# A change to a kernel

A Trainium2 kernel in raw Bass. Each change is traced through the code before it is run; then its result is given, and at the end why.

## The inputs

From the reference program:

~~~python
kernel_name = 'mk_xattn_ffn_d2_seqx_r8_e258b0'
~~~

The reference program's inputs, by name, type and shape:

~~~text
x: float32 [4, 256, 256]
ctx_1024: float32 [4, 256, 128]
fside_BxS2xS2_0: float32 [4, 256, 256]
L0_xattn_Wq: float32 [128, 128]
L0_xattn_bq: float32 [128]
L0_xattn_Wk: float32 [128, 128]
L0_xattn_bk: float32 [128]
L0_ffn_w_fc: float32 [1024, 256]
L0_ffn_w_proj: float32 [256, 1024]
L1_ffn_Wq: float32 [256, 512]
L1_ffn_keys: float32 [4, 128, 2, 64]
L1_ffn_e_down: float32 [2048, 256]
L1_ffn_e_up: float32 [2048, 256]
~~~

## The kernel

This version passes the check below. Parts that the changes do not touch are left out, as marked.

~~~python
from contextlib import ExitStack
import concourse.bass as bass
import numpy as np
from concourse import mybir
ALU = mybir.AluOpType
ACT = mybir.ActivationFunctionType
F32 = mybir.dt.float32
F32R = mybir.dt.float32r
BF16 = mybir.dt.bfloat16
U32 = mybir.dt.uint32
AX = mybir.AxisListType
P = 128
MAGIC = 12582912.0
LN_EPS = 1e-5
SQ_EPS = 1e-6
SQ_MAX = 127.0
TB_BLOCK = 64
TB_MAX = 15.0
TB_FLOOR = 1e-8
SHRINKS = [float(np.float32(s)) for s in np.linspace(0.4, 1.0, 16)]
SHRINK_STEP = 0.04
STEPS = [round(s / SHRINK_STEP) for s in SHRINKS]
MAGIC_BF = 192.0
NOT_BEST = 9.0
def build(nc, x, ctx_1024, fside, wq0, bq0, wk0, bk0, w_fc, w_proj, wq1, keys, e_down, e_up, out):
    B, S, D = x.shape
    C = ctx_1024.shape[2]
    HID = w_fc.shape[0]
    H, NK, _, DK = keys.shape
    E = e_down.shape[0]
    K = 8
    NT = B * S // P
    TPB = S // P
    EROWS = E // NK
    NS = len(SHRINKS)
    CH = 1024
    NBLK = CH // TB_BLOCK
    NCH = 2 * HID * D // P // CH
    NU = NCH * NS
    DEEP = 4
    QF_LATE = 24
    ctx = ExitStack()
    with ctx:
        def sb(name, shape, dt=F32):
            return ctx.enter_context(nc.sbuf_tensor(name, shape, dt))
        def sem(name):
            return ctx.enter_context(nc.semaphore(name))
        X = sb("X", [P, NT, D])
        CTX = sb("CTX", [P, NT, C])
        GUW = sb("GUW", [P, NT, D])
        ctxT = sb("ctxT", [P, B * S])
        XN = sb("XN", [P, NT, D])
        with nc.sbuf_tensor("QP", [P, 2, 2, CH], F32R) as QP:
            pass
        EU = sb("EU", [P, EROWS, D])
        EDT = sb("EDT", [P, 2, E])
# ... lines 57 to 74 left out
        ARENA = 33 * 1024
        arena = sb("arena", [P, ARENA])
        def cut(at, n, dt=F32):
            v = arena[:, at:at + n]
            return v if dt == F32 else v.bitcast(dt)
        KI = 1024
        W = cut(0, 4 * KI)
# ... lines 82 to 93 left out
        ED = cut(24 * KI, 4 * KI).rearrange("p (e d) -> p e d", e=EROWS)
        KY = cut(28 * KI, 512).rearrange("p (h c) -> p h c", h=H)
# ... lines 96 to 103 left out
        def cset(at, n, dt=F32):
            return arena[:, 25 * KI:33 * KI].rearrange("p (s n) -> p s n", s=2)[:, :, at:at + n] if dt == F32 else \
                arena[:, 25 * KI:33 * KI].bitcast(dt).rearrange("p (s n) -> p s n", s=2)[:, :, 2 * at:2 * at + 2 * n]
# ... lines 107 to 120 left out
        G = cut(0, 8 * KI).rearrange("p (s e t) -> p s e t", s=2, e=EROWS)
        PR = cut(8 * KI, 4 * KI).rearrange("p (s e t) -> p s e t", s=2, e=EROWS)
# ... lines 123 to 161 left out
        pair = [ctx.enter_context(nc.psum_tensor(f"pair{i}", [P, 1024], F32)) for i in range(4)]
        bank = [pair[i // 2][:, i % 2 * 512:i % 2 * 512 + 512] for i in range(8)]
        def bk2(i):
            return bank[i][:, :].rearrange("p (a n) -> p a n", a=2)
# ... lines 166 to 171 left out
        GW_BANK = (6, 7, 0, 1)
# ... lines 173 to 179 left out
        s = {n: sem("s_" + n) for n in names}
        block = ctx.enter_context(nc.Block())
        DVE_WEIGHS = NT // 2
        DVE_ROUNDS = 2
        def cbank(b):
            return 7 if b == 1 else 6
        W_UNIT = {27: 0, 42: 1, 58: 2}
        FFN1_UNIT = {29 + 2 * i: i for i in range(16)}
        def qf(g):
            return (qf_early if g < QF_LATE else qf_late)[:, g % DEEP]
        def on_act(g):
            return 0 < g < NU and g % 2 == 1
        @block.sync
        def _(sp):
            def load_w_fc(c):
                sp.dma_start(W[:, c * CH:c * CH + CH].rearrange("p (n d) -> p n d", d=D),
                             w_fc[c * HID // 2:(c + 1) * HID // 2, :].rearrange("(n p) d -> p n d", p=P)
                             ).then_inc(ld[f"wfc{c}"], 16)
            load_w_fc(0)
            sp.dma_start(CTX[:, :, :], ctx_1024.rearrange("b (n p) c -> p (b n) c", p=P)).then_inc(ld["ctx"], 16)
            sp.dma_start(W0[:, 0, :], wq0).then_inc(ld["w0"], 16)
            sp.dma_start(W0[:, 1, :], wk0).then_inc(ld["w0"], 16)
            sp.dma_start(bq[:, :], bq0.rearrange("(p o) -> p o", o=1)).then_inc(ld["b0"], 16)
            sp.dma_start(bk[:, :], bk0.rearrange("(p o) -> p o", o=1)).then_inc(ld["b0"], 16)
            sp.dma_start(X[:, :, :], x.rearrange("b (n p) d -> p (b n) d", p=P)).then_inc(ld["x"], 16)
            sp.dma_start(KY, keys.rearrange("h k a d -> k h (a d)")).then_inc(ld["keys"], 16)
            load_w_fc(1)
            sp.dma_start(ED, e_down.rearrange("(n p) d -> p n d", p=P)).then_inc(ld["ed"], 16)
            sp.dma_start(W[:, 2 * CH:4 * CH].rearrange("p (n d) -> p n d", d=HID),
                         w_proj.rearrange("(n p) d -> p n d", p=P)).then_inc(ld["wproj"], 16)
            sp.dma_start(GUW[:, :, :], fside.rearrange("b (n p) d -> p (b n) d", p=P)).then_inc(ld["guw"], 16)
            sp.dma_start(WQ1[:, :, :], wq1.rearrange("(n p) c -> p n c", p=P)).then_inc(ld["wq1"], 16)
            sp.wait_ge(s["reduced"], NU)
            sp.dma_start(EU[:, :, :], e_up.rearrange("(n p) d -> p n d", p=P)).then_inc(ld["eu"], 16)
            ov = out.rearrange("b (n p) d -> (b n) p d", p=P)
            for t in range(NT):
                sp.wait_ge(s["d_y"], t + 1)
                sp.dma_start(ov[t], yo[:, t % 2, :]).then_inc(s[f"stored{t % 2}"], 16)
            for i in range(2):
                sp.wait_ge(s[f"stored{i}"], 16 * (NT // 2))
        @block.gpsimd
        def _(pool):
            n = [0]
            def link(ins):
                n[0] += 1
                ins.then_inc(s_pool, 1)
                pool.wait_ge(s_pool, n[0])
            link(pool.memset(ident[:, :], 0.0))
            link(pool.affine_select(out=ident[:, :], in_=ident[:, :], compare_op=ALU.not_equal, fill=1.0, base=0,
                                    pattern=[[-1, P]], channel_multiplier=1))
            pool.tensor_copy(identb[:, :], ident[:, :])
            pool.tensor_scalar(nidentr[:, :], ident[:, :], -1.0, None, ALU.mult)
            pool.memset(ones[:, :], 1.0)
            pool.memset(nmagic[:, :], -MAGIC)
            pool.memset(magic[:, :], MAGIC)
            pool.memset(magic_bf[:, :], MAGIC_BF)
            for j in range(NS):
                last = pool.memset(stab[:, 0, j:j + 1], SHRINKS[j])
            link(last)
            for q in range(4):
                link(pool.memset(slot16[32 * q:32 * q + 32, :], 16.0 * q))
            link(pool.iota(iota8[:, 0, :], pattern=[[1, K]], base=0, channel_multiplier=0,
                           allow_small_or_imprecise_dtypes=True))
            pool.memset(lneps[:, :], LN_EPS).then_inc(s_const, 1)
            def square_hidden(i):
                m, half = i // 2, i % 2
                pool.wait_ge(s["f1_e"], i + 1)
                pool.tensor_tensor(h2T[:, m, half * 512:half * 512 + 512], hr[:, i % 2, :], hr[:, i % 2, :],
                                   ALU.mult).then_inc(s["hsq"], 1)
            def split(c):
                pool.wait_ge(s["part1"], c + 1)
                pool.tensor_tensor(QP[:, c % 2, 1, :], qu[:, c % 2, :], QP[:, c % 2, 0, :].bitcast(F32), ALU.subtract
                                   ).then_inc(s["part2"], 1)
            for g in range(NU):
                pool.wait_ge(s["squared"], g + 1)
                if g >= DEEP:
                    pool.wait_ge(s["reduced"], g - DEEP + 1)
                if g == QF_LATE:
                    pool.wait_ge(s["edT_t"], EROWS // 2)
                sq = qd[:, g % 2, :].rearrange("p (b n) -> p b n", b=NBLK)
                pool.tensor_tensor(qf(g), sq[:, :, 0:32], sq[:, :, 32:64], ALU.add).then_inc(s["folded"], 1)
                if g % NS == 12 and g // NS + 1 < NCH:
                    split(g // NS + 1)
                if g - 2 in FFN1_UNIT:
                    square_hidden(FFN1_UNIT[g - 2])
            pool.wait_ge(s["x2"], B)
            pool.iota(iotaJ, pattern=[[1, 64], [0, 32]], base=0, channel_multiplier=0,
                      allow_small_or_imprecise_dtypes=True)
            pool.iota(iotaI, pattern=[[1, P], [0, 32]], base=0, channel_multiplier=0,
                      allow_small_or_imprecise_dtypes=True).then_inc(s_const, 1)
            pool.wait_ge(s_const, 2)
            def ranks(t):
                pool.wait_ge(s["d_simread"], t + 1)
                if t:
                    pool.wait_ge(s["d_packed"], t)
                pool.tensor_copy(i12f[:, :, :, :].rearrange("p a h k -> p h a k"), i12[:, :, :, :]
                                 ).then_inc(s["d_ranks"], 1)
            def coefficient_parts(t):
                pool.wait_ge(s["d_final"], t + 1)
                pv = pack[:, :, :].rearrange("p f (h k) -> p f h k", h=H)
                link(pool.tensor_scalar(coef[:, :, :], fin[:, :, :], 0.0, None, ALU.max))
                link(pool.tensor_copy(pv[:, 2], coef[:, :, :]))
                link(pool.tensor_tensor(cres[:, :, :], coef[:, :, :], pv[:, 2], ALU.subtract))
                link(pool.tensor_copy(pv[:, 3], cres[:, :, :]))
                pool.tensor_tensor(pv[:, 4], cres[:, :, :], pv[:, 3], ALU.subtract).then_inc(s["d_parts"], 1)
            def third_one_hots(t):
                pool.wait_ge(s["d_mask"], t + 1)
                if t:
                    pool.wait_ge(s["d_c_t"], 4 * t)
                pool.tensor_tensor(wc[:, 2], msk, packT[:, t % 2, 4, :].unsqueeze(1).to_broadcast([P, 64, 32]),
                                   ALU.mult).then_inc(s["d_onehot_p"], 1)
            def weigh(t):
                b, i = t // 2, t % 2
                pool.wait_ge(s["d_g_e"], 8 * b + 8)
                gv = G[:, b % 2, :, i * P:i * P + P].rearrange("p e (s g) -> p e s g", s=4)
                pv = PR[:, i, :, :].rearrange("p e (s g) -> p e s g", s=4)
                for q in range(4):
                    pool.wait_ge(s["d_c_e"], 4 * t + q + 1)
                    w = pv[:, :, :, 8 * q:8 * q + 8]
                    pool.tensor_tensor(w, w, gv[:, :, :, 8 * q:8 * q + 8], ALU.mult).then_inc(s["d_weighed"], 1)
            for t in range(NT):
                if 0 < t <= DVE_WEIGHS:
                    weigh(t - 1)
                ranks(t)
                coefficient_parts(t)
                third_one_hots(t)
        @block.tensor
        def _(pe):
            def t4(dst, src, idn):
                for k in range(2):
                    for n in range(2):
                        last = pe.transpose(dst[:, k, n * P:n * P + P], src[:, n, k * P:k * P + P], idn)
                return last
            pe.wait_ge(s_const, 1)
            pe.wait_ge(ld["ctx"], 16)
            for i in range(2):
                for n in range(4):
                    last = pe.transpose(bank[1 + i][:, n * P:n * P + P], CTX[:, 4 * i + n, :], ident[:, :])
                last.then_inc(s["ctxT_t"], 1)
            pe.wait_ge(ld["w0"], 32)
            for w in range(2):
                last = pe.transpose(bank[0][:, w * P:w * P + P], W0[:, w, :], ident[:, :])
            last.then_inc(s["w0T_t"], 1)
            def keys_transposed():
                pe.wait_ge(ld["keys"], 16)
                for h in range(H):
                    last = pe.transpose(bank[3][:, h * P:h * P + P], KY[:, h, :], ident[:, :])
                last.then_inc(s["keyT_t"], 1)
            def attention_inputs(w):
                pe.wait_ge(s["w0T_e"], 1)
                pe.wait_ge(s["ctxT_e"], 2)
                if w:
                    pe.wait_ge(s["keyT_e"], 1)
                for half in range(2):
                    pe.matmul(bank[2 * w + half][:, :], W0[:, 2 + w, :], ctxT[:, half * 512:half * 512 + 512],
                              start=True, stop=True).then_inc(s["qk_t"], 1)
            def energy(b):
                pe.wait_ge(s["qk_e"], 4)
                for n in range(2):
                    at = b * S + n * P
                    last = pe.matmul(bk2(b)[:, n, :], qkT[:, 0, at:at + P], qkT[:, 1, b * S:b * S + S],
                                     start=True, stop=True)
                last.then_inc(s["energy_t"], 1)
            def x_transposed(b):
                pe.wait_ge(s["ln1"], b + 1)
                pe.wait_ge(s["probs_exp"], b + 1)
                t4(bk2(b), XN[:, 2 * b:2 * b + 2, :], ident[:, :]).then_inc(s["xT_t"], 1)
            def probs_transposed(b):
                pe.wait_ge(s["probs"], b + 1)
                pe.wait_ge(s["xT_e"], b + 1)
                t4(bk2(b), att[:, 2 * b:2 * b + 2, :], ident[:, :]).then_inc(s["attT_t"], 1)
            def attend(b):
                pe.wait_ge(s["attT_e"], b + 1)
                for n in range(2):
                    for k in range(2):
                        at = b * S + n * P
                        last = pe.matmul(bk2(b)[:, n, :], xnT[:, k, at:at + P], attT[:, 2 * b + k, :],
                                         start=(k == 0), stop=(k == 1))
                last.then_inc(s["attn_t"], 1)
            def gate_weights_transposed(b):
                pe.wait_ge(ld["guw"], 16)
                t4(bk2(GW_BANK[b]), GUW[:, 2 * b:2 * b + 2, :], ident[:, :]).then_inc(s["guwT_t"], 1)
            def x1_transposed(b):
                pe.wait_ge(s["edT_e"], b + 5)
                pe.wait_ge(s["ln2"], b + 1)
                t4(bk2(b), XN[:, 2 * b:2 * b + 2, :], ident[:, :]).then_inc(s["x2T_t"], 1)
            def e_down_transposed(i):
                pe.wait_ge(ld["ed"], 16)
                if i < 4:
                    pe.wait_ge(s["x1"], i + 1)
                else:
                    pe.wait_ge(s["edT_e"], i - 3)
                t4(bk2(i % 4), ED[:, 2 * i:2 * i + 2, :], ident[:, :]).then_inc(s["edT_t"], 1)
            def w_transposed(c):
                pe.wait_ge(s["wquant"], c + 1)
                for i in range(2):
                    if c == 0:
                        pe.wait_ge(s["x2T_e"], i + 1)
                    else:
                        pe.wait_ge(s["wT_e"], 2 * c - 1 + i)
                    if c < 2:
                        src = W[:, c * CH + i * 512:c * CH + i * 512 + 512].rearrange("p (n d) -> p n d", n=2)
                        t4(bk2(i), src, ident[:, :]).then_inc(s["wT_t"], 1)
                    else:
                        for k in range(4):
                            at = c * CH + (4 * i + k) * P
                            last = pe.transpose(bank[i][:, k * P:k * P + P], W[:, at:at + P], ident[:, :])
                        last.then_inc(s["wT_t"], 1)
            def ffn1(i):
                m, half = i // 2, i % 2
                pe.wait_ge(s["wT_e"], 2 if i < 8 else 4)
                if i < 2:
                    pe.wait_ge(s["x2T_e"], B)
                else:
                    pe.wait_ge(s["f1_e"], i - 1)
                for k in range(2):
                    last = pe.matmul(bank[2 + i % 2], W1T[:, k, m * P:m * P + P],
                                     xnT[:, k, half * 512:half * 512 + 512], start=(k == 0), stop=(k == 1))
                last.then_inc(s["f1_t"], 1)
            for g in range(NU):
                c, j = g // NS, g % NS
                pe.wait_ge(s["part2"], c + 1)
# ... lines 402 to 437 left out
            def ffn2(b, o, tiles=range(TPB)):
                pe.wait_ge(s["squared"], NU)
                for n in tiles:
                    at = b * S + n * P
                    for k in range(HID // P):
                        last = pe.matmul(bk2(F2_BANK[b])[:, n, o * P:o * P + P], h2T[:, k, at:at + P],
                                         W2T[:, k, o * P:o * P + P], start=(k == 0), stop=(k == HID // P - 1))
                return last
# ... lines 446 to 454 left out
            def c_x_transposed(b):
                pe.wait_ge(s["ln3"], b + 1)
                if b < 2:
                    pe.wait_ge(s["guwT_e"], b + 1)
                else:
                    pe.wait_ge(s["x3"], b - 1)
                    pe.wait_ge(s["d_xT_e"], b)
                t4(bk2(cbank(b)), XN[:, 2 * b:2 * b + 2, :], ident[:, :]).then_inc(s["c_xT_t"], 1)
            def c_factors(b):
                pe.wait_ge(s["c_diag"], b + 1)
                for k in range(2):
                    for r in range(2):
                        last = pe.matmul(bk2(cbank(b))[:, r, k * P:k * P + P], ones[:, :], dg[:, b % 2, k, r, :],
                                         start=True, stop=True)
                last.then_inc(s["c_bc_t"], 1)
            def c_quantised_transposed(b):
                pe.wait_ge(s["c_quant"], b + 1)
                pe.wait_ge(s["c_wsb"], b + 1)
                qv = bank[cbank(b)].bitcast(BF16).rearrange("p (w k t) -> p w k t", w=2, k=2)
                for w in range(2):
                    last = t4(qv[:, w], xwq[:, b % 2, w], identb[:, :])
                last.then_inc(s["c_qT_t"], 1)
            def c_row_scales(b):
                pe.wait_ge(s["c_dw"], b + 1)
                for k in range(2):
                    last = pe.matmul(bank[cbank(b)][:, k * P:k * P + P], ones[:, :], dw[:, b % 2, k, :],
                                     start=True, stop=True)
                last.then_inc(s["c_ws_t"], 1)
            def c_first(b):
                pe.wait_ge(s["c_qT_e"], b + 1)
                for n in range(2):
                    for k in range(2):
                        last = pe.matmul(bk2(cbank(b))[:, n, :], xwT[:, b % 2, 0, k, n * P:n * P + P],
                                         xwT[:, b % 2, 1, k, :], start=(k == 0), stop=(k == 1))
                last.then_inc(s["c_h_t"], 1)
            def c_a_transposed(b):
                pe.wait_ge(s["c_a"], b + 1)
                for n in range(2):
                    last = pe.transpose(bank[cbank(b)][:, n * P:n * P + P], av[:, b % 2, n, :], ident[:, :])
                last.then_inc(s["c_aT_t"], 1)
            def c_factors2(b):
                pe.wait_ge(s["c_diag2"], b + 1)
                for r in range(2):
                    last = pe.matmul(bank[cbank(b)][:, r * P:r * P + P], ones[:, :], dg[:, b % 2, 0, r, :],
                                     start=True, stop=True)
                last.then_inc(s["c_bc2_t"], 1)
            def c_quantised2_transposed(b):
                pe.wait_ge(s["c_quant2"], b + 1)
                pe.wait_ge(s["c_wsb2"], b + 1)
                qv = bank[cbank(b)][:, 0:256].bitcast(BF16).rearrange("p (w n t) -> p w n t", w=2, n=2)
                for w in range(2):
                    for n in range(2):
                        last = pe.transpose(qv[:, w, n, :], a2q[:, b % 2, w, n, :], identb[:, :])
                last.then_inc(s["c_q2T_t"], 1)
            def c_row_scales2(b):
                pe.wait_ge(s["c_dw2"], b + 1)
                for k in range(2):
                    last = pe.matmul(bank[cbank(b)][:, k * P:k * P + P], ones[:, :], dw[:, b % 2, k, :],
                                     start=True, stop=True)
                last.then_inc(s["c_ws2_t"], 1)
            def c_second(b):
                pe.wait_ge(s["c_q2T_e"], b + 1)
                for n in range(2):
                    last = pe.matmul(bk2(cbank(b))[:, n, :], a2T[:, b % 2, 0, n * P:n * P + P], a2T[:, b % 2, 1, :],
                                     start=True, stop=True)
                last.then_inc(s["c_y_t"], 1)
            def pre(b):
                pe.wait_ge(s["ln4"], b + 1)
                pe.wait_ge(s["x3"], b + 1)
                t4(bk2(6), XN[:, 2 * b:2 * b + 2, :], ident[:, :]).then_inc(s["d_xT_t"], 1)
# ... lines 525 to 561 left out
            def scatter(b, n):
                t = 2 * b + n
                pe.wait_ge(s["d_onehot"], t + 1)
                pe.wait_ge(s["d_onehot_p"], t + 1)
                for q in range(4):
                    u = 4 * t + q
                    if u - 2 >= 4 * DVE_WEIGHS:
                        pe.wait_ge(s["d_weighed"], u - 1)
                    elif u >= 2:
                        pe.wait_ge(s["d_c_e"], u - 1)
                    for g8 in range(8):
                        g = 8 * q + g8
                        for c in range(3):
                            last = pe.matmul(bank[2 + q % 2][:, g8 * 64:g8 * 64 + 64], oh[:, :, g], wc[:, c, :, g],
                                             start=(c == 0), stop=(c == 2))
                    last.then_inc(s["d_c_t"], 1)
            def up(b, n, lo, hi_):
                t = 2 * b + n
                if lo == 0:
                    pe.wait_ge(s["d_weighed"], 4 * t + 4)
                    if t:
                        pe.wait_ge(s["d_y"], t)
                    else:
                        pe.wait_ge(s["x3"], 2)
                for e in range(lo, hi_):
                    last = pe.matmul(bk2(7)[:, n, :], PR[:, n, e, :], EU[:, e, :], start=(e == 0),
                                     stop=(e == EROWS - 1))
                if hi_ == EROWS:
                    last.then_inc(s["d_up_t"], 1)
            pe.wait_ge(ld["wq1"], 16)
            pe.wait_ge(ld["eu"], 16)
            ffn2(0, 1).then_inc(s["f2_t"], 1)
            ffn2(1, 0)
            c_x_transposed(0)
            ffn2(1, 1).then_inc(s["f2_t"], 1)
            c_factors(0)
            ffn2(2, 1).then_inc(s["f2_t"], 1)
            c_row_scales(0)
            c_x_transposed(1)
            ffn2(3, 1, (0,))
            c_quantised_transposed(0)
            ffn2(3, 1, (1,)).then_inc(s["f2_t"], 1)
            c_first(0)
            c_factors(1)
            gate_weights_transposed(2)
            gate_weights_transposed(3)
            c_a_transposed(0)
            c_factors2(0)
            c_row_scales2(0)
            c_quantised2_transposed(0)
            c_second(0)
            c_row_scales(1)
            c_quantised_transposed(1)
            c_first(1)
            pre(0)
            half_queries(0, 0, 1)
            c_a_transposed(1)
            half_queries(0, 1, 2)
            sims(0, 0)
            experts(0, 0, 2)
            c_factors2(1)
            experts(0, 2, 4)
            c_row_scales2(1)
            experts(0, 4, 5)
            c_quantised2_transposed(1)
            experts(0, 5, 6)
            c_second(1)
            experts(0, 6, 8)
            for b in range(B - 2):
                sims(b, 1)
                scatter(b, 0)
                pre(b + 1)
                c_x_transposed(b + 2)
                half_queries(b + 1, 0, 2)
                experts(b + 1, 0, 2)
                c_factors(b + 2)
                up(b, 0, 0, EROWS)
                experts(b + 1, 2, 3)
                c_row_scales(b + 2)
                experts(b + 1, 3, 4)
                c_quantised_transposed(b + 2)
                sims(b + 1, 0)
                c_first(b + 2)
                scatter(b, 1)
                experts(b + 1, 4, 5)
                c_a_transposed(b + 2)
                experts(b + 1, 5, 7)
                c_factors2(b + 2)
                experts(b + 1, 7, 8)
                up(b, 1, 0, EROWS // 4)
                c_row_scales2(b + 2)
                up(b, 1, EROWS // 4, EROWS // 2)
                c_quantised2_transposed(b + 2)
                up(b, 1, EROWS // 2, EROWS // 4 * 3)
                c_second(b + 2)
                up(b, 1, EROWS // 4 * 3, EROWS)
            sims(B - 2, 1)
            pre(B - 1)
            scatter(B - 2, 0)
            half_queries(B - 1, 0, 2)
            sims(B - 1, 0)
            experts(B - 1, 0, 2)
            up(B - 2, 0, 0, EROWS)
            scatter(B - 2, 1)
            sims(B - 1, 1)
            experts(B - 1, 2, 8)
            up(B - 2, 1, 0, EROWS)
            for n in range(TPB):
                scatter(B - 1, n)
                up(B - 1, n, 0, EROWS)
        @block.scalar
        def _(act):
            act.wait_ge(s_const, 1)
            act.activation(rstd[:, 0:1], lneps[:, 0:1], ACT.Identity)
            n = [0]
            def link(ins, now):
                if now:
                    n[0] += 1
                    ins.then_inc(s_act, 1)
                    act.wait_ge(s_act, n[0])
            def contexts_out():
                for i in range(2):
                    act.wait_ge(s["ctxT_t"], i + 1)
                    act.copy(ctxT[:, i * 512:i * 512 + 512], bank[1 + i][:, :]).then_inc(s["ctxT_e"], 1)
                act.wait_ge(s["w0T_t"], 1)
                act.copy(W0[:, 2:4, :], bank[0][:, 0:2 * P].rearrange("p (w c) -> p w c", w=2)
                         ).then_inc(s["w0T_e"], 1)
            def keys_out():
                act.wait_ge(s["keyT_t"], 1)
                act.copy(keysT[:, :, :], bank[3].rearrange("p (h c) -> p h c", h=H)).then_inc(s["keyT_e"], 1)
            def attention_inputs_out(w):
                act.wait_ge(ld["b0"], 32)
                for half in range(2):
                    act.wait_ge(s["qk_t"], 2 * w + half + 1)
                    act.activation(qkT[:, w, half * 512:half * 512 + 512], bank[2 * w + half], ACT.Identity,
                                   bias=(bq, bk)[w][:, 0:1]).then_inc(s["qk_e"], 1)
            def std(b, n, name):
                act.wait_ge(s[name + "_var"], b + 1)
                act.activation(rstd[:, n * b:n * b + n], mv[:, n * b:n * b + n, 1], ACT.Sqrt,
                               bias=lneps[:, 0:1]).then_inc(s[name + "_std"], 1)
            def exponentials(b):
                act.wait_ge(s["negmax"], b + 1)
                for n in range(2):
                    last = act.activation(att[:, 2 * b + n, :], bk2(b)[:, n, :], ACT.Exp,
                                          bias=nmax[:, 2 * b + n:2 * b + n + 1],
                                          accum_out=esum[:, 2 * b + n:2 * b + n + 1])
                last.then_inc(s["probs_exp"], 1)
            def x_out(b):
                act.wait_ge(s["xT_t"], b + 1)
                act.copy(xnT[:, :, b * S:b * S + S], bk2(b)).then_inc(s["xT_e"], 1)
            def probs_out(b):
                act.wait_ge(s["attT_t"], b + 1)
                act.copy(attT[:, 2 * b:2 * b + 2, :], bk2(b)).then_inc(s["attT_e"], 1)
            def x1_out(b):
                act.wait_ge(s["x2T_t"], b + 1)
                act.copy(xnT[:, :, b * S:b * S + S], bk2(b)).then_inc(s["x2T_e"], 1)
            def e_down_out(i):
                act.wait_ge(s["edT_t"], i + 1)
                act.copy(EDT[:, :, i * S:i * S + S], bk2(i % 4)).then_inc(s["edT_e"], 1)
            def weights_out(c):
                if c == 0:
                    act.wait_ge(s["reduced"], QF_LATE)
                for i in range(2):
                    act.wait_ge(s["wT_t"], 2 * c + i + 1)
                    if c < 2:
                        at = c * 512 + i * 256
                        act.copy(W1T[:, :, at:at + 256], bk2(i)).then_inc(s["wT_e"], 1)
                    else:
                        act.copy(W2T[:, 4 * i:4 * i + 4, (c - 2) * P:(c - 1) * P],
                                 bank[i].rearrange("p (k o) -> p k o", k=4)).then_inc(s["wT_e"], 1)
            def relu(i):
                act.wait_ge(s["f1_t"], i + 1)
                if i >= 2:
                    act.wait_ge(s["hsq"], i - 1)
                act.activation(hr[:, i % 2, :], bank[2 + i % 2], ACT.Relu).then_inc(s["f1_e"], 1)
            def absolute(c):
                act.wait_ge(s["scaled"], c + 1)
                act.activation(qu[:, c % 2, :], qu[:, c % 2, :], ACT.Abs).then_inc(s["absolute"], 1)
            def upper(c):
                act.wait_ge(s["absolute"], c + 1)
                act.copy(QP[:, c % 2, 0, :], qu[:, c % 2, :]).then_inc(s["part1"], 1)
            def scale_round(g):
                if g >= DEEP:
                    act.wait_ge(s["clipped"], g - DEEP + 1)
                act.activation(qy[:, g % DEEP, :], qu[:, g // NS % 2, :], ACT.Identity, bias=magic_bf[:, 0:1],
                               scale=1.0 / STEPS[g % NS]).then_inc(s["y_act"], 1)
            absolute(0)
            upper(0)
            scale_round(1)
            scale_round(3)
            contexts_out()
            for g in range(NU):
                if on_act(g + 4):
                    scale_round(g + 4)
                act.wait_ge(s["diff"], g + 1)
                if g >= 2:
                    act.wait_ge(s["folded"], g - 1)
                act.activation(qd[:, g % 2, :], pair[2 + g % 2][:, :], ACT.Square).then_inc(s["squared"], 1)
                if g == 1:
                    std(0, NT, "ln1")
                    keys_out()
                if g in (2, 4):
                    attention_inputs_out(g // 2 - 1)
                for b in range(B):
                    if g == 8 + b // 2:
                        exponentials(b)
# ... lines 768 to 788 left out
            def c_root(b):
                act.wait_ge(s["c_ratio"], b + 1)
                act.activation(sm[:, b, 1, :], tmpa[:, b, :], ACT.Sqrt).then_inc(s["c_root"], 1)
            def c_diag(b):
                act.wait_ge(s["c_factor"], b + 1)
                for k in range(2):
                    for r in range(2):
                        last = act.activation(dg[:, b % 2, k, r, :], ident[:, :], ACT.Identity,
                                              scale=sm[:, b, r, k:k + 1])
                last.then_inc(s["c_diag"], 1)
            def c_diag2(b):
                act.wait_ge(s["c_factor2"], b + 1)
                for r in range(2):
                    last = act.activation(dg[:, b % 2, 0, r, :], ident[:, :], ACT.Identity, scale=sm2[:, b, r:r + 1])
                last.then_inc(s["c_diag2"], 1)
# ... lines 804 to 816 left out
            def c_integers_out(b):
                act.wait_ge(s["c_qT_t"], b + 1)
                act.copy(xwT[:, b % 2].rearrange("p w k t -> p (w k t)"), bank[cbank(b)].bitcast(BF16)
                         ).then_inc(s["c_qT_e"], 1)
            def c_row_scales_out(b):
                act.wait_ge(s["c_ws_t"], b + 1)
                act.copy(wsb[:, b % 2, :], bank[cbank(b)][:, 0:256]).then_inc(s["c_wsb"], 1)
            def c_silu(b):
                act.wait_ge(s["c_h"], b + 1)
                act.activation(sg[:, b % 2], hh[:, b % 2, :, 0:C], ACT.Silu).then_inc(s["c_silu"], 1)
            def c_root2(b):
                act.wait_ge(s["c_ratio2"], b + 1)
                act.activation(sm2[:, b, 1:2], t2a[:, b:b + 1], ACT.Sqrt).then_inc(s["c_root2"], 1)
# ... lines 830 to 840 left out
                               ACT.Identity, bias=nmagic[:, 0:1]).then_inc(s["c_int2"], 1)
            def c_integers2_out(b):
                act.wait_ge(s["c_q2T_t"], b + 1)
                act.copy(a2T[:, b % 2].rearrange("p w t -> p (w t)"), bank[cbank(b)][:, 0:256].bitcast(BF16)
                         ).then_inc(s["c_q2T_e"], 1)
            def c_row_scales2_out(b):
                act.wait_ge(s["c_ws2_t"], b + 1)
                act.copy(wsb[:, b % 2, :], bank[cbank(b)][:, 0:256]).then_inc(s["c_wsb2"], 1)
            def tokens_out(b):
                act.wait_ge(s["d_xT_t"], b + 1)
                act.copy(xT4[:, b % 2], bk2(6)).then_inc(s["d_xT_e"], 1)
            def queries(b, halves=(0, 1)):
                for i in halves:
                    act.wait_ge(s["d_q_t"], 2 * b + i + 1)
                    act.copy(qT4[:, b % 2, 2 * i:2 * i + 2, :], bk2(4 + i)).then_inc(s["d_q_e"], 1)
            def coefficients_out(t, quarters=range(4)):
                if t >= 2:
                    act.wait_ge(s["d_up_t"], t - 1)
                pv = PR[:, t % 2, :, :].rearrange("p e (s g) -> p g s e", s=4)
                for q in quarters:
                    act.wait_ge(s["d_c_t"], 4 * t + q + 1)
                    cv = bank[2 + q % 2][:, :].rearrange("p (g s e) -> p g s e", g=8, s=4)
                    act.copy(pv[:, 8 * q:8 * q + 8], cv).then_inc(s["d_c_e"], 1)
            def gate(b, lo, hi_):
                for i in range(lo, hi_):
                    g = 8 * b + i
                    act.wait_ge(s["d_g_t"], g + 1)
                    if b >= 2:
                        act.wait_ge(s["d_weighed"], 8 * (b - 1))
                    act.activation(G[:, b % 2, 2 * i:2 * i + 2, :], bk2(4 + i % 2), ACT.Silu).then_inc(s["d_g_e"], 1)
            std(0, 2, "ln3")
            c_root(0)
            c_diag(0)
            std(1, 2, "ln3")
            c_integers(0)
            c_row_scales_out(0)
            std(2, 2, "ln3")
            c_integers_out(0)
            c_root(1)
            c_diag(1)
            std(3, 2, "ln3")
            c_silu(0)
            c_root2(0)
            c_diag2(0)
            c_integers2(0)
            c_row_scales2_out(0)
            c_integers2_out(0)
            c_integers(1)
            c_row_scales_out(1)
            std(0, 2, "ln4")
            c_integers_out(1)
            tokens_out(0)
            c_silu(1)
            queries(0, (0,))
            c_root2(1)
            c_diag2(1)
            queries(0, (1,))
            gate(0, 0, 2)
            c_integers2(1)
            gate(0, 2, 4)
            c_row_scales2_out(1)
            gate(0, 4, 5)
            c_integers2_out(1)
            gate(0, 5, 8)
            coefficients_out(0, (0, 1))
            std(1, 2, "ln4")
            coefficients_out(0, (2, 3))
            for b in range(B - 2):
                if b:
                    coefficients_out(2 * b)
                tokens_out(b + 1)
                queries(b + 1)
                c_root(b + 2)
                c_diag(b + 2)
                gate(b + 1, 0, 2)
                c_integers(b + 2)
                gate(b + 1, 2, 3)
                c_row_scales_out(b + 2)
                gate(b + 1, 3, 4)
                c_integers_out(b + 2)
                c_silu(b + 2)
                coefficients_out(2 * b + 1)
                gate(b + 1, 4, 5)
                c_root2(b + 2)
                c_diag2(b + 2)
                gate(b + 1, 5, 6)
                c_integers2(b + 2)
                gate(b + 1, 6, 7)
                c_row_scales2_out(b + 2)
                gate(b + 1, 7, 8)
                c_integers2_out(b + 2)
                std(b + 2, 2, "ln4")
            tokens_out(B - 1)
            queries(B - 1)
            gate(B - 1, 0, 8)
        @block.vector
        def _(dve):
            n = [0]
            def link(ins):
                n[0] += 1
                ins.then_inc(s_dve, 1)
                dve.wait_ge(s_dve, n[0])
            def ln_stats(b, nt, name):
                for t in range(nt * b, nt * b + nt):
                    ins = dve.bn_stats(stats[:, t, :], X[:, t, :])
                link(ins)
                for t in range(nt * b, nt * b + nt):
                    ins = dve.bn_aggr(mv[:, t, :], stats[:, t, :])
                ins.then_inc(s[name + "_var"], 1)
            def ln_apply(b, nt, name):
                if nt == NT:
                    dve.wait_ge(s[name + "_std"], 1)
                else:
                    dve.wait_ge(s[name + "_std"], b + 1)
                link(dve.reciprocal(rstd[:, nt * b:nt * b + nt], rstd[:, nt * b:nt * b + nt]))
                for t in range(nt * b, nt * b + nt):
                    ins = dve.tensor_scalar(XN[:, t, :], X[:, t, :], mv[:, t, 0:1], rstd[:, t:t + 1],
                                            ALU.subtract, ALU.mult)
                    if nt == NT and t % 2:
                        ins.then_inc(s[name], 1)
                if nt != NT:
                    ins.then_inc(s[name], 1)
            base = qs[:, 0:2, :]
            amax, rbase, errmin, best, scale, rscale = (qs[:, 2 + i, :] for i in range(6))
            def blocks(v):
                return v.rearrange("p (b n) -> p b n", n=TB_BLOCK)
            def spread(v):
                return v.unsqueeze(2).to_broadcast([P, NBLK, TB_BLOCK])
            def prepare(c):
                w = blocks(W[:, c * CH:c * CH + CH])
                dve.wait_ge(ld[("wfc0", "wfc1", "wproj", "wproj")[c]], 16)
                link(dve.tensor_reduce(amax, w, AX.X, ALU.max, apply_absolute_value=True))
                link(dve.tensor_scalar(base[:, c % 2, :], amax, TB_FLOOR, float(np.float32(1.0 / TB_MAX)),
                                       ALU.max, ALU.mult))
                link(dve.reciprocal(rbase, base[:, c % 2, :]))
                link(dve.tensor_scalar(rbase, rbase, 1.0 / SHRINK_STEP, None, ALU.mult))
            def scale_weights(c):
                w = blocks(W[:, c * CH:c * CH + CH])
                dve.tensor_tensor(blocks(qu[:, c % 2, :]), w, spread(rbase), ALU.mult).then_inc(s["scaled"], 1)
            def choose(c):
                e = err[:, c % 2]
                dve.wait_ge(s["reduced"], (c + 1) * NS)
                link(dve.tensor_reduce(errmin, e, AX.X, ALU.min))
                link(dve.tensor_tensor(errm, e, errmin.unsqueeze(2).to_broadcast([P, NBLK, NS]), ALU.is_gt))
                link(dve.scalar_tensor_tensor(errm, errm, NOT_BEST, stab[:, :, :].to_broadcast([P, NBLK, NS]),
                                              ALU.mult, ALU.max))
                link(dve.tensor_reduce(best, errm, AX.X, ALU.min))
                link(dve.tensor_tensor(scale, base[:, c % 2, :], best, ALU.mult))
                link(dve.reciprocal(rscale, scale))
            def quantise(c):
                w, t = blocks(W[:, c * CH:c * CH + CH]), blocks(qt)
                link(dve.tensor_tensor(t, w, spread(rscale), ALU.mult))
                link(dve.tensor_scalar(qt, qt, TB_MAX, -TB_MAX, ALU.min, ALU.max))
                link(dve.tensor_scalar(qt, qt, MAGIC, MAGIC, ALU.add, ALU.subtract))
            def dequantise(c):
                w, t = blocks(W[:, c * CH:c * CH + CH]), blocks(qt)
                link(dve.tensor_tensor(t, t, spread(scale), ALU.mult))
                link(dve.tensor_tensor(t, t, w, ALU.subtract))
                dve.tensor_tensor(w, w, t, ALU.add).then_inc(s["wquant"], 1)
            def scale_round(g):
                dve.wait_ge(s["absolute"], g // NS + 1)
                if g >= DEEP:
                    dve.wait_ge(s["clipped"], g - DEEP + 1)
                dve.tensor_scalar(qy[:, g % DEEP, :], qu[:, g // NS % 2, :], 1.0 / STEPS[g % NS], MAGIC_BF,
                                  ALU.mult, ALU.add).then_inc(s["y_dve"], 1)
            def clip(g):
                ys = [u for u in range(g + 1) if on_act(u) == on_act(g)]
                dve.wait_ge(s["y_act" if on_act(g) else "y_dve"], len(ys))
                if g >= DEEP:
                    dve.wait_ge(s["diff"], g - DEEP + 1)
                dve.tensor_scalar(qr[:, g % DEEP, :], qy[:, g % DEEP, :], MAGIC_BF + TB_MAX, MAGIC_BF, ALU.min,
                                  ALU.subtract).then_inc(s["clipped"], 1)
            def sum_error(g):
                dve.wait_ge(s["folded"], g + 1)
                dve.tensor_reduce(err[:, g // NS % 2, :, g % NS], qf(g), AX.X, ALU.add
                                  ).then_inc(s["reduced"], 1)
            prepare(0)
            scale_weights(0)
            dve.wait_ge(s_const, 1)
            scale_round(0)
            clip(0)
            dve.wait_ge(s["part1"], 1)
            dve.tensor_tensor(QP[:, 0, 1, :], qu[:, 0, :], QP[:, 0, 0, :].bitcast(F32), ALU.subtract)
            for j in range(NS):
                ins = dve.tensor_scalar(stepI[:, j, :], ident[:, :], float(STEPS[j]), None, ALU.mult)
                if j == 1:
                    ins.then_inc(s["part2"], 1)
                    scale_round(2)
                    clip(1)
            clip(2)
            for g in range(NU):
                if g + 4 < NU and not on_act(g + 4):
                    scale_round(g + 4)
                if g + 3 < NU:
                    clip(g + 3)
                if g >= 3:
                    sum_error(g - 3)
                if g == 0:
                    dve.wait_ge(ld["x"], 16)
                    ln_stats(0, NT, "ln1")
                if g == 3:
                    ln_apply(0, NT, "ln1")
                if g == 6:
                    dve.wait_ge(s["ctxT_e"], 2)
                    dve.tensor_reduce(m_w2[:, :], ctxT[:, :].rearrange("p (b t) -> p b t", b=B), AX.X, ALU.max,
                                      apply_absolute_value=True)
                for b in range(B):
                    if g == 8 + b // 2:
                        dve.wait_ge(s["energy_t"], b + 1)
                        dve.tensor_reduce(nmax[:, 2 * b:2 * b + 2], bk2(b), AX.X, ALU.max, negate=True
                                          ).then_inc(s["negmax"], 1)
                    if g == 11 + b // 2:
                        dve.wait_ge(s["probs_exp"], b + 1)
                        link(dve.reciprocal(rsum[:, 2 * b:2 * b + 2], esum[:, 2 * b:2 * b + 2]))
                        for t in (2 * b, 2 * b + 1):
                            ins = dve.tensor_scalar(att[:, t, :], att[:, t, :], rsum[:, t:t + 1], None, ALU.mult)
                        ins.then_inc(s["probs"], 1)
                    if g == 18 + b // 2:
                        dve.wait_ge(s["attn_t"], b + 1)
                        xb = X[:, 2 * b:2 * b + 2, :]
                        dve.tensor_tensor(xb, xb, bk2(b), ALU.add).then_inc(s["x1"], 1)
                        dve.wait_ge(s["x1"], b + 1)
                        ln_stats(b, 2, "ln2")
                    if g == 21 + b // 2:
                        dve.wait_ge(s["xT_t"], B)
                        ln_apply(b, 2, "ln2")
                if g >= NS and g % NS == 3:
                    choose(g // NS - 1)
                if g >= NS and g % NS == 4:
                    quantise(g // NS - 1)
                if g >= NS and g % NS == 8:
                    dequantise(g // NS - 1)
                if g % NS == 7 and g // NS + 1 < NCH:
                    prepare(g // NS + 1)
                if g % NS == 8 and g // NS + 1 < NCH:
                    scale_weights(g // NS + 1)
            for g in range(NU - 3, NU):
                sum_error(g)
            choose(NCH - 1)
            quantise(NCH - 1)
            dequantise(NCH - 1)
            def gate_weight_maxima(b):
                dve.wait_ge(s["guwT_t"], b + 1)
                dve.tensor_reduce(m_ws[:, b, :], bk2(GW_BANK[b]), AX.X, ALU.max, apply_absolute_value=True
                                  ).then_inc(s["guwT_e"], 1)
            def x2(b):
                dve.wait_ge(s["f2_t"], b + 1)
                xb = X[:, 2 * b:2 * b + 2, :]
                dve.tensor_tensor(xb, xb, bk2(F2_BANK[b]), ALU.add).then_inc(s["x2"], 1)
                dve.wait_ge(s["x2"], b + 1)
                ln_stats(b, 2, "ln3")
            def c_ratio(b):
                dve.wait_ge(s["c_xT_t"], b + 1)
                link(dve.tensor_reduce(m_xs[:, b, :], bk2(cbank(b)), AX.X, ALU.max, apply_absolute_value=True))
                dve.tensor_scalar(tmpa[:, b, :], m_xs[:, b, :], SQ_EPS, None, ALU.max)
                link(dve.tensor_scalar(tmpb[:, b, :], m_ws[:, b, :], SQ_EPS, None, ALU.max))
                link(dve.reciprocal(tmpb[:, b, :], tmpb[:, b, :]))
                dve.tensor_tensor(tmpa[:, b, :], tmpa[:, b, :], tmpb[:, b, :], ALU.mult).then_inc(s["c_ratio"], 1)
            def c_factor(b):
                dve.wait_ge(s["c_root"], b + 1)
                link(dve.tensor_scalar(sm[:, b, 1, :], sm[:, b, 1, :], SQ_EPS, None, ALU.max))
                dve.reciprocal(sm[:, b, 0, :], sm[:, b, 1, :]).then_inc(s["c_factor"], 1)
            def row_scales(m, inv, name):
                link(dve.tensor_scalar(m, m, SQ_EPS, float(np.float32(1.0 / SQ_MAX)), ALU.max, ALU.mult))
                dve.reciprocal(inv, m).then_inc(s[name], 1)
            def c_round(b):
                dve.wait_ge(s["c_bc_t"], b + 1)
                sl = slice(2 * b, 2 * b + 2)
                xv, wv = xs[:, b % 2], ws[:, b % 2]
                bc = bk2(cbank(b))
                dve.tensor_tensor(xv, XN[:, sl, :], bc[:, 0:1, :].to_broadcast([P, 2, D]), ALU.mult)
                link(dve.tensor_tensor(wv, GUW[:, sl, :], bc[:, 1:2, :].to_broadcast([P, 2, D]), ALU.mult))
                dve.tensor_reduce(rsc[:, b, 0:2], xv, AX.X, ALU.max, apply_absolute_value=True)
                link(dve.tensor_reduce(rsc[:, b, 2:4], wv, AX.X, ALU.max, apply_absolute_value=True))
                row_scales(rsc[:, b, :], rin[:, b, :], "c_pre")
                if b < DVE_ROUNDS:
                    dve.wait_ge(s["c_pre"], b + 1)
                    for i in range(2):
                        ins = dve.tensor_scalar(xv[:, i, :], xv[:, i, :], rin[:, b, i:i + 1], MAGIC, ALU.mult, ALU.add)
                    link(ins)
                    link(dve.tensor_scalar(xwq[:, b % 2, 0], xv, MAGIC, None, ALU.subtract))
            def c_clip(b):
                dve.wait_ge(s["c_int"], b + 1)
                v = xwq[:, b % 2].rearrange("p w n d -> p (w n d)")
                dve.tensor_scalar(v, v, -SQ_MAX, SQ_MAX, ALU.max, ALU.min).then_inc(s["c_quant"], 1)
            def c_clip2(b):
                dve.wait_ge(s["c_int2"], b + 1)
                v = a2q[:, b % 2].rearrange("p w n i -> p (w n i)")
                dve.tensor_scalar(v, v, -SQ_MAX, SQ_MAX, ALU.max, ALU.min).then_inc(s["c_quant2"], 1)
            def c_h(b):
                dve.wait_ge(s["c_h_t"], b + 1)
                dve.wait_ge(s["c_quant"], b + 1)
                for i in range(2):
                    ins = dve.scalar_tensor_tensor(hh[:, b % 2, i, :], bk2(cbank(b))[:, i, :], rsc[:, b, i:i + 1],
                                                   wsb[:, b % 2, :], ALU.mult, ALU.mult)
                ins.then_inc(s["c_h"], 1)
            def c_a(b):
                dve.wait_ge(s["c_silu"], b + 1)
                dve.tensor_tensor(av[:, b % 2], sg[:, b % 2], hh[:, b % 2, :, C:2 * C], ALU.mult
                                  ).then_inc(s["c_a"], 1)
            def c_ratio2(b):
                dve.wait_ge(s["c_aT_t"], b + 1)
                link(dve.tensor_reduce(m_a[:, b:b + 1], bank[cbank(b)][:, 0:256], AX.X, ALU.max,
                                       apply_absolute_value=True))
                dve.tensor_scalar(t2a[:, b:b + 1], m_a[:, b:b + 1], SQ_EPS, None, ALU.max)
                link(dve.tensor_scalar(t2b[:, b:b + 1], m_w2[:, b:b + 1], SQ_EPS, None, ALU.max))
                link(dve.reciprocal(t2b[:, b:b + 1], t2b[:, b:b + 1]))
                dve.tensor_tensor(t2a[:, b:b + 1], t2a[:, b:b + 1], t2b[:, b:b + 1], ALU.mult
                                  ).then_inc(s["c_ratio2"], 1)
            def c_factor2(b):
                dve.wait_ge(s["c_root2"], b + 1)
                link(dve.tensor_scalar(sm2[:, b, 1:2], sm2[:, b, 1:2], SQ_EPS, None, ALU.max))
                dve.reciprocal(sm2[:, b, 0:1], sm2[:, b, 1:2]).then_inc(s["c_factor2"], 1)
# ... lines 1154 to 1169 left out
            def x3(b):
                dve.wait_ge(s["c_y_t"], b + 1)
                for i in range(2):
                    ins = dve.scalar_tensor_tensor(yy[:, b % 2, i, :], bk2(cbank(b))[:, i, :], rsc2[:, b, i:i + 1],
                                                   wsb[:, b % 2, :], ALU.mult, ALU.mult)
                link(ins)
                xb = X[:, 2 * b:2 * b + 2, :]
                dve.tensor_tensor(xb, xb, yy[:, b % 2], ALU.add).then_inc(s["x3"], 1)
                dve.wait_ge(s["x3"], b + 1)
                ln_stats(b, 2, "ln4")
            def top8(t):
                dve.wait_ge(s["d_sim_t"], t + 1)
                for h in range(H):
                    for a in range(2):
                        ins = dve.max(s12[:, h, a, :], bank[a][:, h * NK:h * NK + NK])
                link(ins)
                if t:
                    dve.wait_ge(s["d_ranks"], t)
                for h in range(H):
                    for a in range(2):
                        ins = dve.max_index(i12[:, h, a, :], s12[:, h, a, :], bank[a][:, h * NK:h * NK + NK])
                ins.then_inc(s["d_simread"], 1)
# ... lines 1192 to 1221 left out
            def over(t, f, cols):
                return packT[:, t % 2, f, :].unsqueeze(1).to_broadcast([P, cols, 32])
            def mask(t):
                dve.wait_ge(s["d_packed"], t + 1)
                if t:
                    dve.wait_ge(s["d_onehot_p"], t)
                dve.tensor_tensor(msk, iotaJ, over(t, 0, 64), ALU.is_equal).then_inc(s["d_mask"], 1)
            def one_hots(t):
                if t:
                    dve.wait_ge(s["d_c_t"], 4 * t)
                dve.tensor_tensor(oh, iotaI, over(t, 1, P), ALU.is_equal)
                dve.wait_ge(s["d_mask"], t + 1)
                for c in range(2):
                    ins = dve.tensor_tensor(wc[:, c], msk, over(t, 2 + c, 64), ALU.mult)
                ins.then_inc(s["d_onehot"], 1)
# ... lines 1237 to 1249 left out
            def result(t):
                dve.wait_ge(s["d_up_t"], t + 1)
                if t >= 2:
                    dve.wait_ge(s[f"stored{t % 2}"], 16 * (t // 2))
                dve.tensor_tensor(yo[:, t % 2, :], X[:, t, :], bk2(7)[:, t % 2, :], ALU.add).then_inc(s["d_y"], 1)
# ... lines 1255 to 1345 left out
_INS = ["x", "ctx_1024", "fside_BxS2xS2_0", "L0_xattn_Wq", "L0_xattn_bq", "L0_xattn_Wk", "L0_xattn_bk",
        "L0_ffn_w_fc", "L0_ffn_w_proj", "L1_ffn_Wq", "L1_ffn_keys", "L1_ffn_e_down", "L1_ffn_e_up"]
def kernel(**inputs):
# ... lines 1349 to 1354 left out
    for name in _INS:
        a = _np.ascontiguousarray(inputs[name])
        arrays[f"in_{name}_dram"] = a
        args.append(nc.dram_tensor(f"in_{name}_dram", a.shape, _mybir.dt.from_np(a.dtype), kind="ExternalInput").ap())
    out = nc.dram_tensor("out_dram", (4, 256, 256), _mybir.dt.float32, kind="ExternalOutput").ap()
# ... lines 1360 to 1363 left out
~~~

## The check

Each version is built for the chip and then run in the instruction-level simulator with its race detector on. The run must end, and the outputs must be finite and agree with the reference within bounds. A version can fail by a data race, a semaphore race, a deadlock, NaN or inf, wrong values, a read of memory that it has not written, or a refusal by the build. The simulator fills memory that was never written with NaN and refuses most reads of bytes that still belong to an earlier tile. The race detector takes semaphore waits and drains, with what follows from them, as order. Queue order serves between TensorE's matmuls and transposes, except in the row-tile case below; on another engine it does not order a compute instruction's write after an earlier compute instruction's read, whatever the distance. It also counts as data races, when nothing orders them, two engines on one PSUM bank and 32-partition quadrant, reads included; two matmuls from different row tiles of one tiling mode into one bank and quadrant; and two Pool instructions in which different Q7 cores both read or both write the same 16 partitions, the cores being counted from each operand's start partition. A wait on an engine's compute instruction covers its earlier compute instructions. Most reads of SBUF or PSUM bytes last written under another tensor's name are refused, padding included.

## Change 1, to the kernel above

~~~diff
--- before.py
+++ after.py
@@ -303,7 +303,7 @@
                 ranks(t)
                 coefficient_parts(t)
                 third_one_hots(t)
-        @block.tensor
+        block.tensor
         def _(pe):
             def t4(dst, src, idn):
                 for k in range(2):
@@ -669,7 +669,7 @@
             for n in range(TPB):
                 scatter(B - 1, n)
                 up(B - 1, n, 0, EROWS)
-        @block.scalar
+        block.scalar
         def _(act):
             act.wait_ge(s_const, 1)
             act.activation(rstd[:, 0:1], lneps[:, 0:1], ACT.Identity)
@@ -933,7 +933,7 @@
             tokens_out(B - 1)
             queries(B - 1)
             gate(B - 1, 0, 8)
-        @block.vector
+        block.vector
         def _(dve):
             n = [0]
             def link(ins):
@@ -1045,17 +1045,17 @@
                     dve.tensor_reduce(m_w2[:, :], ctxT[:, :].rearrange("p (b t) -> p b t", b=B), AX.X, ALU.max,
                                       apply_absolute_value=True)
                 for b in range(B):
-                    if g == 8 + b // 2:
+                    if g == 7 + b // 2:
                         dve.wait_ge(s["energy_t"], b + 1)
                         dve.tensor_reduce(nmax[:, 2 * b:2 * b + 2], bk2(b), AX.X, ALU.max, negate=True
                                           ).then_inc(s["negmax"], 1)
-                    if g == 11 + b // 2:
+                    if g == 10 + b // 2:
                         dve.wait_ge(s["probs_exp"], b + 1)
                         link(dve.reciprocal(rsum[:, 2 * b:2 * b + 2], esum[:, 2 * b:2 * b + 2]))
                         for t in (2 * b, 2 * b + 1):
                             ins = dve.tensor_scalar(att[:, t, :], att[:, t, :], rsum[:, t:t + 1], None, ALU.mult)
                         ins.then_inc(s["probs"], 1)
-                    if g == 18 + b // 2:
+                    if g == 17 + b // 2:
                         dve.wait_ge(s["attn_t"], b + 1)
                         xb = X[:, 2 * b:2 * b + 2, :]
                         dve.tensor_tensor(xb, xb, bk2(b), ALU.add).then_inc(s["x1"], 1)
~~~

### Trace

1. Hunks in order.
   - `@block.tensor` becomes the bare expression `block.tensor` above `def _(pe)`. This touches every matmul and transpose, all PSUM banks, and the semaphores that TensorE raises (`ctxT_t`, `diff`, `d_c_t` and others).
   - `@block.scalar` becomes `block.scalar` above `def _(act)`. This touches every ScalarE instruction and `squared`, `absolute`, `part1`, `y_act`, `f1_e` and others.
   - `@block.vector` becomes `block.vector` above `def _(dve)`. This touches `scaled`, `clipped`, `reduced`, `x2`, `d_y` and others.
   - The softmax maxima move from unit 8 + b//2 to 7 + b//2 (`nmax`, `negmax`).
   - The normalisation moves from 11 to 10 (`rsum`, `att`, `probs`).
   - The residual add moves from 18 to 17 (`X`, `x1`, `ln2_var`).

2. What does a bare `block.tensor` do? The line reads an attribute and drops the result. `def _(pe):` below it then only binds the name `_`. In the passing code the decorator hands the function to the block; that is how the body gets traced. Nothing in the printed lines calls `_` by name, and each later `def _` rebinds it. The indentation stays equal, so the text is valid Python and no syntax error stops the build. TensorE therefore receives none of its instructions.

3. The same reading holds for `block.scalar` and `block.vector`. Two decorators survive: `@block.sync` and `@block.gpsimd`. The emitted program is thus the SP stream and the Pool stream only.

4. Could a block with some engines missing be refused? A block holding only a gpsimd stream is an ordinary form, so an absent engine body gives no refusal by itself. The tensors and semaphores are allocated outside the bodies, so no allocation changes.

5. Pool stream, first trips. The memsets, `affine_select`, the `slot16` fills and `iota8` use the local `link`, which raises `s_pool` and waits for it on Pool itself, so these complete. `lneps` raises `s_const` to 1. Then the loop starts with g = 0: `pool.wait_ge(s["squared"], g + 1)` needs `squared` >= 1. Its printed increment is `act.activation(qd[:, g % 2, :], ...).then_inc(s["squared"], 1)` inside the scalar body, which is no longer emitted. The value stays 0. Pool stops at its first unit, before any read of `qd`, so no unwritten read happens there.

6. SP stream. The input loads from `load_w_fc(0)` to `WQ1` have no wait before them and land in separate places: `W` columns by chunk, `CTX`, `W0`, `bq`, `bk`, `X`, `KY`, `ED`, `GUW`, `WQ1`. `ED` covers arena words 24K to 28K and `KY` starts at 28K, so these do not overlap. `W` ends at 4K. No compute instruction reads them now. Then comes `sp.wait_ge(s["reduced"], NU)`. `NU` is `NCH * NS`: `ffn1` runs m up to 7, so HID is 1024, D is 256, NCH = 2·1024·256/128/1024 = 4, and NU = 64. The printed increment of `reduced` is in `sum_error(g)` on DVE, which is not emitted. `reduced` stays 0 against 64.

7. Could SP pass that wait another way? Pool raises only `folded`, `part2`, `hsq`, `s_const` and the `d_` ones, all after its blocked wait, and none is `reduced`. The store loop's `d_y` increment is likewise in the vector body. Neither stream can release the other.

8. Does a race come first? Before the stops, Pool writes constants and SP writes loaded tensors. Shared load semaphores, such as `w0` raised twice to 32, have no waiter left. No two accesses to the same bytes appear in the printed part of this prefix, and PSUM is untouched.

9. The unit shifts, were they traced: DVE at g = 7 has already issued `clip(10)` before waiting on `energy_t`, so TensorE could reach its tenth unit. The place of `energy` among the left-out lines 402 to 437 is unseen, so this is not settled. It has no effect, because the vector body is never traced.

10. Weighing: the fault met first, on every schedule, is Pool at `squared` >= 1 with SP at `reduced` >= 64, both semaphores without any producer. No output is ever stored. The forecast is a hang.

Verdict before the run: it deadlocks (chance of passing: 3 in 100).

### Result

The version deadlocked.

~~~text
DeadlockException: Deadlock detected!
simulate(): machine quiescent with 9 timeline(s) still parked — deadlock:
  Core 0: SP is stuck at I-66 (DMACopy, kernel.py:213): s_reduced (Sem156) is 0 and must be >= 64. Nothing found on this core adds to it.
  Core 0: PL is stuck at I-128 (TensorTensor, kernel.py:260): s_squared (Sem154) is 0 and must be >= 1. Nothing found on this core adds to it.
  Core 0: ACT is stuck at I-523 (EventSemaphore): barrier_Pool_Activation_PE_DVE_SP_release (Sem97) is 0 and must be >= 1. PL I-532 (EventSemaphore) would add 4, but comes 239 instructions after I-128, where PL is stuck.
  Core 0: PE is stuck at I-525 (EventSemaphore): barrier_Pool_Activation_PE_DVE_SP_release (Sem97) is 0 and must be >= 1. PL I-532 (EventSemaphore) would add 4, but comes 239 instructions after I-128, where PL is stuck.
  Core 0: DVE is stuck at I-527 (EventSemaphore): barrier_Pool_Activation_PE_DVE_SP_release (Sem97) is 0 and must be >= 1. PL I-532 (EventSemaphore) would add 4, but comes 239 instructions after I-128, where PL is stuck.
~~~

## Trying a fix

Steps 2, 3, 5 and 6 found it: SP needs `s_reduced` at 64 and Pool needs `s_squared` at 1; both stay 0 because three compute bodies were never registered. The repair must restore those three decorators; `@block.sync` and `@block.gpsimd` are intact, and the unit shifts can stay.

~~~diff
--- before.py
+++ after.py
@@ -304,5 +304,5 @@
                 coefficient_parts(t)
                 third_one_hots(t)
-        block.tensor
+        @block.tensor
         def _(pe):
             def t4(dst, src, idn):
@@ -670,5 +670,5 @@
                 scatter(B - 1, n)
                 up(B - 1, n, 0, EROWS)
-        block.scalar
+        @block.scalar
         def _(act):
             act.wait_ge(s_const, 1)
@@ -934,5 +934,5 @@
             queries(B - 1)
             gate(B - 1, 0, 8)
-        block.vector
+        @block.vector
         def _(dve):
             n = [0]
~~~

All five streams are emitted again, so `squared` and `reduced` regain their producers. The hidden risk is the three shifts. At its unit 7 DVE has issued `clip(10)` and `sum_error(4)`, which lets TensorE and ScalarE run several units ahead; units 10 and 17 have the same lead. The semaphores still order the bank reads and `X` writes. Only the unseen places of `energy` and `attend` could close a cycle, and that is unlikely. Chance of passing: 88 in 100.

The patched version passed the check.

The run confirms that the restored bodies cure the deadlock, with no order added and no overlap given up. It took the maxima at 7, the normalisation at 10 and the residual add at 17 together, so no shift is proven alone; it was not run on a chip. Only the three removed decorators are taken back. The forecast's worry about `energy` and `attend` was a guess at left-out lines; no cycle appeared. Its "only" was too narrow: `attn_t` also hangs on the calls of `x_transposed`, `probs_transposed`, `x_out` and `probs_out`, and the places of those calls are left out too. The printed code shows no other place to mend.

## Why change 1 failed

The deciding rule is that a wait needs a producer in the emitted program. It follows from the code and the message. Before the change, each decorator handed its function to the block, so every wait in the SP and Pool streams met its increment. The Trainium skill's page on debugging hangs lists unsatisfiable semaphore waits as a cause of hangs, so a chip would hang too (not run).

The trace in hindsight. The trace's forecast was right, by the real cause. Steps 2, 5 and 6 decided it.

Step 3 is false in "the SP stream and the Pool stream only": ACT, PE and DVE also carry barrier instructions, where they park.

Step 5 is false in saying that the memsets use `link`: only the first memset of `ident`, the last `stab` memset and the `slot16` memsets do. Those of `ones`, `nmagic`, `magic`, `magic_bf`, `lneps` and the earlier `stab` columns do not. They wait on nothing, so Pool still reaches its blocked wait.

Step 7 is false in "all after its blocked wait": Pool raises `s_const` to 1 on the `lneps` memset before that wait, and it also raises `s_pool`, which the list omits. Neither is a semaphore that the two blocked waits test.

Step 8 is false in "No two accesses to the same bytes": on Pool the memset and `affine_select` both write `ident`, and `tensor_copy` and `tensor_scalar` then read it. The `link` waits order each of these writes before what follows, so there is still no race.

Step 9 left the unit shifts open because the place of `energy` is left out. The patched version keeps the shifts to 7, 10 and 17 with all bodies present, and it passed, so together they are safe in the simulator.

To carry over. When a change touches the line above an engine's function, check that it still registers the body with the block; if not, list every wait on other engines whose increments lived in that body.
